# A change to a kernel

A Trainium2 kernel in raw Bass. Each change is traced through the code before it is run; then its result is given, and at the end why.

## The inputs

The reference program's inputs, by name, type and shape:

~~~text
L0_attn_hidden_states: float32 [2, 512, 512]
L0_attn_in_proj_w: float32 [18560, 512]
L0_attn_conv_w: float32 [10240, 1, 4]
L0_attn_conv_b: float32 [10240]
L0_attn_dt_bias: float32 [128]
L0_attn_A_log: float32 [128]
L0_attn_D: float32 [128]
L0_attn_norm_weight: float32 [8192]
L0_attn_out_proj_w: float32 [512, 8192]
L0_ffn_W_base: float32 [512, 512]
L0_ffn_b_base: float32 [512]
L0_ffn_W_router: float32 [8, 512]
L0_ffn_A: float32 [8, 16, 512]
L0_ffn_B: float32 [8, 512, 16]
~~~

## The kernel

This version passes the check below. Parts that the changes do not touch are left out, as marked.

~~~python
from contextlib import ExitStack
import concourse.bass as bass
from concourse import mybir
F32 = mybir.dt.float32
F32R = mybir.dt.float32r
ACT = mybir.ActivationFunctionType
ALU = mybir.AluOpType
AX_X = mybir.AxisListType.X
P = 128
def preln_mamba2_moe_kernel(nc, x_d, wmain_d, wbc_d, wdt_d, par_d, bcpar_d, head_d, wo_d,
                            wbase_d, bbase_d, wrouter_d, lora_a_d, lora_b_d, out_d):
    NB, NT = x_d.shape[0], x_d.shape[1]
    T = NT * P
    HID = x_d.shape[3]
    KC = HID // P
    NTILE = wmain_d.shape[0]
    NG = wbc_d.shape[0]
    NR = NTILE // NG
    NH = 2 * NTILE
    HD = 64
    NE = wrouter_d.shape[2]
    RANK = P // NE
# ... lines 23 to 27 left out
    with ExitStack() as ctx:
# ... lines 29 to 34 left out
        xacc = sb("xacc", [P, NB, NT, HID])
        xhi = sb("xhi", [P, KC, T], F32R)
        xlo = sb("xlo", [P, KC, T], F32R)
        c_res = sb("c_res", [P, NG, T])
        b_res = sb("b_res", [P, NG, NT, P])
# ... lines 40 to 42 left out
        a_hi = sb("a_hi", [P, NT, NH], F32R)
        a_lo = sb("a_lo", [P, NT, NH])
# ... lines 45 to 52 left out
        a_neg = sb("a_neg", [P, 1])
        wdt_hi = sb("wdt_hi", [P, KC, NH], F32R)
        wdt_lo = sb("wdt_lo", [P, KC, NH], F32R)
        ident = sb("ident", [P, P])
        ones = sb("ones", [P, P])
        upto = sb("upto", [P, P])
        after = sb("after", [P, P])
# ... lines 60 to 62 left out
        whi = sb("whi", [P, 2, 2, KC, P], F32R)
        wlo = sb("wlo", [P, 2, 2, KC, P], F32R)
# ... lines 65 to 68 left out
        seg_hi = sb("seg_hi", [P, 2, 2, NT, P], F32R)
        seg_lo = sb("seg_lo", [P, 2, 2, NT, P], F32R)
        u = sb("u", [P, T])
        th = sb("th", [P, T])
        thg = sb("thg", [P, T])
        hs = sb("hs", [P, 2, T])
        sg = sb("sg", [P, 2, T])
        ex = sb("ex", [P, 2, NT, P])
        m_t = sb("m_t", [P, 2, 2, NT, P])
        sdo = sb("sdo", [P, 2, NS * P])
        x_dt = sb("x_dt", [P, NT, P])
# ... lines 80 to 86 left out
        sq = sb("sq", [P, T])
# ... lines 88 to 93 left out
        mean = sb("mean", [P, NB, NT])
        var_eps = sb("var_eps", [P, NB, NT])
        rstd = sb("rstd", [P, NB, NT])
        red = sb("red", [P, 8, NB * NT])
# ... lines 98 to 115 stand in the diff
        u_c, th_c = y1, thg
        exp_acs_d = nc.dram_tensor("exp_acs_scratch", [NH, T], F32, kind="Internal").ap()
        acc = [psum(f"acc{t}") for t in range(NT)]
        bank_a, bank_b, bank_c, bank_d = psum("bank_a"), psum("bank_b"), psum("bank_c"), psum("bank_d")
        def chunks(bank, lo=0, hi=NT):
            return bank[:, lo * P:hi * P].rearrange("p (c l) -> p c l", l=P)
        def heads_of(table, r, g, hi=NT):
            return table[:].rearrange("p c (r i g) -> p r c i g", r=NR, i=2)[:, r, 0:hi, :, g]
        def per_channel(cols, n):
# ... lines 125 to 131 stand in the diff
            "w_in0 w_in1 wo_in0 wo_in1 w_hi w_lo seg_rhs wo_scaled wo_hi wo_lo "
# ... lines 133 to 142 stand in the diff
                eng.sem_inc(s[name], 1)
        class Tile:
            def __init__(self, b, it, n):
                self.g, self.q, self.r = n % NG, n % 2, it + n // NG
                self.before = (b * NTILE + it * NG) + n
                self.n = it * NG + n
                self.pair = (b * (NTILE // 2) + it * (NG // 2)) + n // 2
                self.group = (b * NR + it) + n // NG
            def has_before(self, k=1):
                return not isinstance(self.n, int) or self.n >= k
        def done(eng, name, tile, k=1, each=1):
            eng.wait_ge(s[name], tile.before * each + (k + CREDIT.get(name, 0)))
        def steps(eng, b, step):
            def at(it, n, inside):
# ... lines 157 to 163 stand in the diff
                    at(it, n, True)
            for n in range((NR - 1) * NG + 2, NTILE + 1):
                at(0, n, False)
        def bc_steps(eng, b, step):
# ... lines 168 to 192 stand in the diff
                def bc(gp, g, h, j, half):
                    if gp is None:
                        return
                    if j >= 1:
                        sp.wait_ge(s["bc_lo"], b * NG + g)
                        sp.wait_ge(s["bc_hi"], b * NG + g)
                    sp.dma_start(wraw[:, (j + 1) % 2, :], wbc_d[gp]).then_inc(s[f"bc_in{(j + 1) % 2}"], 16)
# ... lines 200 to 207 left out
                def step(tp, ta, tb, tc):
                    if tp and not (isinstance(tp.n, int) and tp.n < 2):
                        sp.wait_ge(s["w_hi"], tp.before - 1)
                        sp.wait_ge(s["w_lo"], tp.before - 1)
                        sp.dma_start(wraw[:, tp.q, :], wmain_d[tp.n]).then_inc(s[f"w_in{tp.q}"], 16)
                    if tb:
                        if tb.has_before(2):
                            sp.wait_ge(s["wo_scaled"], tb.before - 1 + 1)
                        sp.dma_start(woraw[:, tb.q, :], wo_d[tb.n]).then_inc(s[f"wo_in{tb.q}"], 16)
                    if ta:
                        if ta.has_before(2):
                            done(sp, "y_off", ta, -1)
                        by_head = exp_acs_d.rearrange("(r i g) t -> r i g t", i=2, g=NG)
                        for i in range(2):
                            row = by_head[ta.r, i, ta.g, P:T] if isinstance(ta.r, int) else \
                                by_head[bass.ds(ta.r, 1), i, ta.g, P:T][0]
                            sp.dma_start(sdo[i * HD:(i + 1) * HD, ta.q, :], row.unsqueeze(0).to_broadcast([HD, NS * P]))\
# ... lines 225 to 232 stand in the diff
            for n, (row, t) in enumerate(FFN_ORDER):
                sp.wait_ge(s["f_add"], n + 1)
                sp.dma_start(out_d[row, t], xacc[:, row, t, :]).then_inc(s["out_done"], 16)
            sp.wait_ge(s["out_done"], 16 * NT * NB)
        @block.gpsimd
        def _(pool):
# ... lines 239 to 243 left out
            for e in range(NE):
                last = v.memset(rank8[:, e:e + 1], float(NE - e))
# ... lines 246 to 259 left out
            with pool.Fori(0, NB) as b:
                def bc(gp, g, h, j, half):
# ... lines 262 to 265 left out
                    if j >= 1:
                        pool.wait_ge(s["bc_pe"], (b * NG + g) * 2)
                    v.tensor_tensor(wlo[:, o].rearrange("p a k c -> p (a k c)"), wraw[:, o, :],
# ... lines 269 to 275 stand in the diff
                            done(pool, "y_sq", tc)
                            done(pool, "sq_acc", tc, 0)
                            v.tensor_tensor(sqacc[:], sqacc[:], sq[:], ALU.add).then_inc(s["sq_acc"], 1)
                        else:
                            done(pool, "y_sq", tc)
                            pool.sem_inc(s["sq_acc"], 1)
                    if tp:
# ... lines 283 to 288 stand in the diff
                        if tp.has_before(2):
                            done(pool, "seg_pe", tp, -2, 2)
                        for i in range(2):
                            for table, dst in ((a_hi[:].bitcast(F32), seg_hi), (a_lo[:], seg_lo)):
                                col = table.rearrange("p c (r i g) -> p r c i g", r=NR, i=2)[:, tp.r, :, i, tp.g]
                                v.tensor_tensor(dst[:, tp.q, i], upto[:].unsqueeze(1).to_broadcast([P, NT, P]),
                                                col.unsqueeze(2).to_broadcast([P, NT, P]),
                                                ALU.mult).then_inc(s["seg_rhs"], 1)
                    if tc and tc.g == NG - 1:
                        pool.wait_ge(s["ms_done"], tc.group + 1)
                        v.tensor_tensor(rms[:], ms[:], neg_half[:, 0:NT], ALU.pow).then_inc(s["rms_done"], 1)
# ... lines 300 to 308 stand in the diff
            credit(act, "y_hi", "y_sq", "wo_scaled")
            act.wait_ge(s["consts_in"], 64)
            v.activation(a_neg[:], head[:, 1:2], ACT.Exp).then_inc(s["wdt_ready"], 1)
            v.activation(wdt_hi[:], wdt_raw, ACT.Copy).then_inc(s["wdt_ready"], 1)
            with act.Fori(0, NB) as b:
                for t in range(NT):
# ... lines 315 to 324 stand in the diff
                    v.activation(a_tok[:], chunks(acc[0]), ACT.Copy).then_inc(s["dt_tables"], 1)
                    v.activation(a_hi[:], chunks(acc[0]), ACT.Copy).then_inc(s["dt_tables"], 1)
                    act.wait_ge(s["dt_sums"], b * 3 + 3)
                    v.activation(exp_acs[:], bank_d[:], ACT.Exp).then_inc(s["dt_done"], 1)
                    v.activation(decay[:], chunks(acc[1]), ACT.Exp).then_inc(s["dt_done"], 1)
                    v.activation(chunk_decay[:], chunks(bank_c), ACT.Exp).then_inc(s["dt_done"], 1)
                def bc(gp, g, h, j, half):
# ... lines 332 to 340 left out
                    if g is not None:
                        banks = BC_BANKS[j % 2]
                        for k, dst in ((0, u), (1, u_c)):
                            act.wait_ge(s["bc_pe"], (b * NG + g) * 2 + (k + 1))
                            if j >= 1:
                                act.wait_ge(s["bc_silu"], (b * NG + g) * 2 + (k - 1))
# ... lines 347 to 360 stand in the diff
                        if ta.has_before():
                            done(act, "silu", ta, 0)
                        hp = hpar[:, bass.ds(ta.n, 1), :]
                        v.activation(u[:], bank_a[:], ACT.Identity, scale=hp[:, 0, TAP3:TAP3 + 1],
                                     bias=hp[:, 0, BIAS:BIAS + 1]).then_inc(s["u0"], 1)
                    if tc:
# ... lines 367 to 375 left out
                        else:
                            if tc.g > 1:
                                done(act, "sq_acc", tc, 0)
                            elif tc.has_before(2):
                                act.wait_ge(s["sq_acc"], tc.before - 1 + 1)
                            v.activation(sq[:], yg[:], ACT.Square).then_inc(s["y_sq"], 1)
                    if tp:
# ... lines 383 to 388 stand in the diff
                        done(act, "conv", ta, 3, 3)
                        v.activation(th[:], u[:], ACT.Tanh).then_inc(s["tanh_h"], 1)
                        done(act, "gate_pe", ta)
                        if ta.has_before():
                            done(act, "sgate", ta, 0)
                        v.activation(thg[:], bank_c[:], ACT.Tanh, scale=0.5).then_inc(s["tanh_g"], 1)
# ... lines 395 to 398 left out
                    if tb:
# ... lines 400 to 407 left out
                        v.activation(wohi[:], wop[:], ACT.Copy).then_inc(s["wo_hi"], 1)
                    if ta:
                        done(act, "seg_pe", ta, 2, 2)
# ... lines 411 to 428 stand in the diff
            credit(dve, "y_lo", "group_done")
            dve.wait_ge(s["consts_in"], 64)
            v.tensor_scalar(hpar[:], par[:, :, 0:5], 0.5, None, ALU.mult)
# ... lines 432 to 434 left out
            dve.wait_ge(s["wdt_ready"], 3)
            v.tensor_scalar(a_neg[:], a_neg[:], -1.0, None, ALU.mult).then_inc(s["wdt_ready"], 1)
# ... lines 437 to 442 stand in the diff
                even, odd = stats[:, :, :, 1], stats[:, :, :, 4]
                v.tensor_tensor(mv[:, 0], even, odd, ALU.add)
                v.tensor_tensor(mv[:, 1], even, odd, ALU.subtract)
                v.tensor_tensor(mv[:, 2], stats[:, :, :, 2], stats[:, :, :, 5], ALU.add).then_inc(s["ln_agg"], 1)
                dve.wait_ge(s["ln_agg"], m * 3 + 1)
                v.tensor_scalar(mean[:], mv[:, 0], 0.5, None, ALU.mult)
                v.scalar_tensor_tensor(out=mv[:, 3], in0=mv[:, 1], scalar=0.25, in1=mv[:, 1],
                                       op0=ALU.mult, op1=ALU.mult).then_inc(s["ln_agg"], 1)
                dve.wait_ge(s["ln_agg"], m * 3 + 2)
                v.scalar_tensor_tensor(out=mv[:, 4], in0=mv[:, 2], scalar=1.0 / HID, in1=mv[:, 3],
                                       op0=ALU.mult, op1=ALU.add).then_inc(s["ln_agg"], 1)
# ... lines 454 to 460 stand in the diff
                    v.tensor_scalar(xn[:, t, :], xacc[:, b, t, :], mean[:, b, t:t + 1], rstd[:, b, t:t + 1],
                                    ALU.subtract, ALU.mult).then_inc(s["ln_xn"], 1)
                for t in range(NT):
                    dve.wait_ge(s["ln_hi"], b * NT + (t + 1))
                    v.tensor_tensor(xlo[:, :, t * P:(t + 1) * P], chunks(acc[t], 0, KC),
# ... lines 466 to 474 stand in the diff
                                             op0=ALU.mult, op1=ALU.min), 2)
# ... lines 476 to 493 stand in the diff
                        for lag in range(1, 4):
                            for k, dst in ((0, u), (1, u_c)):
                                if lag == 1:
                                    dve.wait_ge(s["bc_u0"], (b * NG + g) * 2 + (k + 1))
                                else:
                                    dve.wait_ge(s["bc_conv"], (b * NG + g) * 6 + (2 * lag - 3 + k))
                                hp = hbcpar[:, bass.ds(g * 2 + k, 1), :]
                                v.scalar_tensor_tensor(out=dst[:, lag:T], in0=banks[k][:, 0:T - lag],
# ... lines 502 to 507 stand in the diff
                                        ALU.mult).then_inc(s["bc_g_done"], 1)
                    if g is not None:
                        for k, (src, t_src, dst) in enumerate(((u, th, hs[:, j % 2, :]), (u_c, th_c, c_res[:, g, :]))):
# ... lines 511 to 534 left out
                def join_group(tiles):
                    for t in tiles:
                        v.scalar_tensor_tensor(out=xacc[:, b, t, :], in0=acc[t][:], scalar=rms[:, t:t + 1],
                                               in1=xacc[:, b, t, :], op0=ALU.mult, op1=ALU.add)\
                            .then_inc(s["group_done"], 1)
                def step(tp, ta, tb, tc):
# ... lines 541 to 560 left out
                    if tc:
                        done(dve, "y_hi", tc)
                        if tc.has_before():
# ... lines 564 to 576 stand in the diff
                        done(dve, "tanh_g", ta)
                        v.scalar_tensor_tensor(out=sg[:, ta.q, :], in0=thg[:], scalar=1.0, in1=bank_c[:],
                                               op0=ALU.add, op1=ALU.mult).then_inc(s["sgate"], 1)
# ... lines 580 to 582 left out
                        v.tensor_tensor(m_t[:, ta.q, 0], ex[:, 0], g_res[:, ta.g], ALU.mult).then_inc(s["mdone"], 1)
# ... lines 584 to 604 left out
                        v.tensor_tensor(m_t[:, ta.q, 1], ex[:, 1], g_res[:, ta.g], ALU.mult).then_inc(s["mdone"], 1)
# ... lines 606 to 617 left out
                phase_end(dve, b, 1)
            layernorm(1)
            for row in range(NB):
# ... lines 621 to 633 stand in the diff
            fchain(v.reduce_sum(red[:, 1], picks[:, 1], AX_X), 4)
            fchain(v.reciprocal(red[:, 2], red[:, 1]), 5)
            fchain(v.tensor_tensor(picks[:, 3], picks[:, 1], wide(2), ALU.mult), 6)
# ... lines 637 to 648 left out
            v.reciprocal(red[:, 0], red[:, 7]).then_inc(s["f_v"], 1)
            v.tensor_tensor(picks[:, 9], picks[:, 4], wide(3), ALU.mult)
            fchain(v.tensor_tensor(picks[:, 10], picks[:, 7], wide(5), ALU.mult), 20)
# ... lines 652 to 664 stand in the diff
            for n, (row, t) in enumerate(FFN_ORDER):
                dve.wait_ge(s["f_base"], n + 1)
                dve.wait_ge(s["f_out"], n + 1)
                v.tensor_tensor(xacc[:, row, t, :], xacc[:, row, t, :], FFN_BANKS[row][t][:], ALU.add)\
                    .then_inc(s["f_add"], 1)
        @block.tensor
        def _(pe):
            v = nc.tensor
            credit(pe, "out_pe", "ssq_pe")
            def split_product(out, lhi, llo, rhi, rlo, start=True, stop=True):
                terms = [(lhi, rhi), (lhi, rlo), (llo, rhi)]
                for k in range(KC):
                    for j, (a, c) in enumerate(terms):
                        last = v.matmul(out, a(k), c(k), start=start and k == 0 and j == 0,
                                        stop=stop and k == KC - 1 and j == 2)
                return last
            def project(bank, w_hi, w_lo):
                return split_product(bank[:], w_hi, w_lo, lambda k: xhi[:, k, :], lambda k: xlo[:, k, :])
            def transposes(src, dst):
                for k in range(4):
                    last = v.transpose(dst[:, k * P:(k + 1) * P], src[:, k * P:(k + 1) * P], ident[:])
# ... lines 686 to 688 left out
            with pe.Fori(0, NB) as b:
                for t in range(NT):
                    pe.wait_ge(s["ln_xn"], b * NT + (t + 1))
# ... lines 692 to 701 stand in the diff
                        last = v.matmul(bank_d[:, c * P:(c + 1) * P], a_tok[:, c, :], upto[:], start=True, stop=True)
                    last.then_inc(s["dt_sums"], 1)
                    a_flat = a_tok[:].rearrange("p c h -> p (c h)")
                    v.matmul(acc[1][:], after[:], a_flat, start=True, stop=True).then_inc(s["dt_sums"], 1)
                    v.matmul(bank_c[:], ones[:], a_flat, start=True, stop=True).then_inc(s["dt_sums"], 1)
                def bc(gp, g, h, j, half):
                    if g is not None:
                        pe.wait_ge(s["bc_lo"], b * NG + (g + 1))
                        if j >= 2:
                            pe.wait_ge(s["bc_conv"], (b * NG + (g - 1)) * 6)
                        for k, bank in enumerate(BC_BANKS[j % 2]):
                            project(bank, lambda kc: whi[:, j % 2, k, kc, :],
# ... lines 714 to 729 stand in the diff
                                cc = c_res[:, h, c * P:(c + 1) * P]
                            else:
                                cc = c_res[:].rearrange("p g (c l) -> p g c l", l=P)[:, h, c, :]
                            last = v.matmul(bank_d[:, c * P:(c + 1) * P], hs[:, o, c * P:(c + 1) * P], cc,
                                            start=True, stop=True)
                        last.then_inc(s["bc_g"], 1)
                bc_steps(pe, b, bc)
                phase_end(pe, b, 0)
                def segment_sums(ta, i):
                    last = None
                    for k, rhs in enumerate((seg_hi, seg_lo)):
# ... lines 741 to 755 stand in the diff
                            done(pe, "y_off", tb, 0)
                        for c in range(NS):
                            last = v.matmul(bank_b[:, c * P:(c + 1) * P], b_res[:, tb.g, c, :], x_dec[:, c, :],
                                            start=True, stop=True)
                        last.then_inc(s["state_pe"], 1)
                    if ta:
                        if ta.has_before():
                            done(pe, "x_dt_done", ta, 0)
                        project(bank_c, lambda k: whi[:, ta.q, 0, k, :], lambda k: wlo[:, ta.q, 0, k, :])\
                            .then_inc(s["gate_pe"], 1)
                        done(pe, "seg_rhs", ta, 4, 4)
# ... lines 767 to 772 stand in the diff
                        for t in range(NT):
                            tok = slice(t * P, (t + 1) * P)
                            if tc.g == 0 and tc.has_before():
                                pe.wait_ge(s["group_done"], tc.group * NT + (t + 2 - NT))
                            v.matmul(acc[t][:], yhi[:, tok], wohi[:], start=tc.g == 0, stop=False)
# ... lines 778 to 794 stand in the diff
                            done(pe, "sgate", ta)
                        for t in range(NT):
                            last = v.matmul(bank_c[:, t:t + 1], sqacc[:, t * P:(t + 1) * P], ones[:, 0:1],
                                            start=True, stop=True)
                        last.then_inc(s["ssq_pe"], 1)
# ... lines 800 to 802 left out
                    if tb:
                        done(pe, "state_done", tb, 2 * NS - 1, 2 * NS - 1)
                        for c in range(1, NT):
                            last = v.matmul(bank_b[:, c * P:(c + 1) * P], state[:, c - 1, :],
                                            c_res[:, tb.g, c * P:(c + 1) * P], start=True, stop=True)
                        last.then_inc(s["yoff_pe"], 1)
                    if ta:
# ... lines 810 to 814 left out
                        transposes(hs[:, ta.q, :], bank_c).then_inc(s["tr_pe"], 1)
                steps(pe, b, step)
                phase_end(pe, b, 1)
            for row in range(NB):
                for t in range(NT):
# ... lines 820 to 858 stand in the diff
    f = {k[3:]: np.asarray(v) for k, v in inputs.items()}
    HID, NH, HD, NR, NG, N = 512, 128, 64, 8, 8, 128
    inter = NH * HD
# ... lines 862 to 872 left out
    conv = np.concatenate([f["attn_conv_w"][:, 0, :], f["attn_conv_b"][:, None]], axis=1)
# ... lines 874 to 876 left out
    bc = conv[inter:].reshape(2, NG, N, 5).transpose(2, 1, 0, 3).reshape(N, 2 * NG, 5)
# ... lines 878 to 883 left out
    return dict(
# ... lines 885 to 887 left out
        lora_b=f["ffn_B"].transpose(0, 2, 1).reshape(-1, HID),
# ... lines 889 to 904 left out
~~~

## The check

Each version is built for the chip and then run in the instruction-level simulator with its race detector on. The run must end, and the outputs must be finite and agree with the reference within bounds. A version can fail by a data race, a semaphore race, a deadlock, NaN or inf, wrong values, a read of memory that it has not written, or a refusal by the build. The simulator fills memory that was never written with NaN and refuses most reads of bytes that still belong to an earlier tile.

## Change 1, to the kernel above

~~~diff
--- before.py
+++ after.py
@@ -98,18 +98,21 @@
         xn = m_t[:].rearrange("p q i c l -> p (q i c l)").rearrange("p (t d) -> p t d", t=NT)
         ffn = c_res[:].rearrange("p g t -> p (g t)")
         w_base = ffn[:, 0:KC * HID].rearrange("p (k o) -> p k o", k=KC)
-        lora_a = ffn[:, 2048:2048 + KC * P].rearrange("p (k o) -> p k o", k=KC)
-        lora_b = ffn[:, 2560:2560 + HID]
-        b_base = ffn[:, 3072:3072 + HID]
-        w_router = ffn[:, 3584:3584 + KC * NE].rearrange("p (k o) -> p k o", k=KC)
+        SMALL = P + NE
+        w_small = ffn[:, 2048:2048 + KC * SMALL].rearrange("p (k o) -> p k o", k=KC)
+        lora_b = ffn[:, 2592:2592 + HID]
+        b_base = ffn[:, 3104:3104 + HID]
+        w_base_hi = whi[:].rearrange("p q a k c -> p (q a k c)").rearrange("p (k o) -> p k o", k=KC)
+        w_base_lo = wlo[:].rearrange("p q a k c -> p (q a k c)").rearrange("p (k o) -> p k o", k=KC)
         spare = g_res[:].rearrange("p g c l -> p (g c l)")
         ffn_xn = [xn, spare[:, 0:NT * HID].rearrange("p (t d) -> p t d", t=NT)]
         ffn_xt = [wraw[:].rearrange("p q (k t) -> p (q k) t", t=T),
                   spare[:, NT * HID:2 * NT * HID].rearrange("p (k t) -> p k t", t=T)]
         picks = b_res[:].rearrange("p g c l -> p (g c l)")[:, 0:12 * NB * NT * NE]\
             .rearrange("p (a t e) -> p a t e", a=12, e=NE)
-        comb_x = ex
-        comb_t = [u, th]
+        ffn_xhi = [xhi[:], seg_hi[:].rearrange("p q i c l -> p (q i) (c l)")]
+        ffn_xlo = [xlo[:], seg_lo[:].rearrange("p q i c l -> p (q i) (c l)")]
+        hw = ex[:].rearrange("p i c l -> p (i c) l")
         hw_t = [y1, sq]
         wdt_raw = u[:].rearrange("p (k h) -> p k h", k=KC)
         dt_t, a_t = sqacc, yg
@@ -125,7 +128,7 @@
             return cols.unsqueeze(3).to_broadcast([P, n, 2, HD])
         s = {k: sem(k) for k in (
             "consts_in consts_pool consts_ready wdt_ready "
-            "x_in phase "
+            "x_in0 x_in1 phase "
             "ln_stats ln_agg ln_var ln_rstd ln_xn ln_tr ln_hi ln_lo "
             "dt_pe dt_v dt_act dt_tr dt_tables dt_sums dt_done "
             "bc_in0 bc_in1 bc_hi bc_lo bc_pe bc_u0 bc_conv bc_th bc_silu bc_tr bc_g bc_b_done bc_g_done "
@@ -133,10 +136,12 @@
             "hs_pe gate_pe seg_pe tr_pe state_pe ydiag_pe yoff_pe out_pe ssq_pe "
             "u0 conv tanh_h tanh_g silu sgate exp_seg mdone exp_acs_out sdo_in0 sdo_in1 x_dt_done x_dec_done state_done "
             "y_skip y_off y_sum y_gated y_hi y_lo y_sq sq_acc ms_done rms_done group_done "
-            "ffn_in f_xn f_tr f_xt f_router f_lora f_base f_combt f_ct f_hw f_out f_v f_act f_add out_done").split()}
+            "ffn_in f_whi f_wlo f_xn f_tr f_xt f_xhi f_xlo f_small f_base f_hw f_hwt f_ht f_out f_v f_act f_add out_done").split()}
         BC_BANKS = [(bank_a, bank_b), (acc[2], acc[3])]
         FFN_ORDER = [(row, t) for row in reversed(range(NB)) for t in range(NT)]
         FFN_BANKS = [acc, [bank_a, bank_b, bank_c, bank_d]]
+        small_banks = [(lo, min(lo + 3, NB * NT), acc[lo // 3][:, 0:(min(lo + 3, NB * NT) - lo) * SMALL]
+                        .rearrange("p (t o) -> p t o", o=SMALL)) for lo in range(0, NB * NT, 3)]
         CREDIT = dict(out_pe=1, y_hi=1, y_sq=1, y_lo=1, sq_acc=1, ssq_pe=1, group_done=1, wo_scaled=1, phase=1)
         def credit(eng, *names):
             for name in names:
@@ -157,7 +162,7 @@
                 def tile(k):
                     return Tile(b, it, n + k) if inside or 0 <= n + k < NTILE else None
                 step(tile(2), tile(1), tile(0), tile(-1))
-            for n in range(-2, 2):
+            for n in range(-1, 2):
                 at(0, n, False)
             with eng.Fori(0, NR - 1) as it:
                 for n in range(2, NG + 2):
@@ -168,25 +173,26 @@
             half = b * (NG // 2)
             step(0, None, None, -1, half)
             step(1, 0, None, 0, half)
-            step(2, 1, 0, 1, half + 1)
+            step(2, 1, None, 1, half + 1)
+            step(3, 2, 0, 2, half + 1)
             with eng.Fori(0, (NG - 4) // 2) as it:
-                for j in (2, 3):
-                    step(it * 2 + (j + 1), it * 2 + j, it * 2 + (j - 1), j, (half + it) + (j + 1) // 2)
-            step(NG - 1, NG - 2, NG - 3, NG - 2, half + (NG - 1) // 2)
-            step(None, NG - 1, NG - 2, NG - 1, half)
-            step(None, None, NG - 1, NG, half)
+                for j in (3, 4):
+                    step(it * 2 + (j + 1), it * 2 + j, it * 2 + (j - 2), j, (half + it) + (j + 1) // 2)
+            step(None, NG - 1, NG - 3, NG - 1, half)
+            step(None, None, NG - 2, NG, half)
+            step(None, None, NG - 1, NG + 1, half)
         def phase_end(eng, b, k):
             eng.drain().then_inc(s["phase"], 1)
             eng.wait_ge(s["phase"], (b * 2 + k) * 4 + 5)
         block = ctx.enter_context(nc.Block())
         @block.sync
         def _(sp):
+            sp.dma_start(xacc[:, 0], x_d[0].rearrange("t p d -> p t d")).then_inc(s["x_in0"], 16)
             sp.dma_start(par[:], par_d).then_inc(s["consts_in"], 16)
             sp.dma_start(bcpar[:], bcpar_d).then_inc(s["consts_in"], 16)
             sp.dma_start(head[:], head_d).then_inc(s["consts_in"], 16)
             sp.dma_start(wdt_raw, wdt_d).then_inc(s["consts_in"], 16)
-            for row in range(NB):
-                sp.dma_start(xacc[:, row], x_d[row].rearrange("t p d -> p t d")).then_inc(s["x_in"], 16)
+            sp.dma_start(xacc[:, 1], x_d[1].rearrange("t p d -> p t d")).then_inc(s["x_in1"], 16)
             credit(sp, "phase")
             with sp.Fori(0, NB) as b:
                 sp.wait_ge(s["phase"], b * 8 + 1)
@@ -225,8 +231,8 @@
                                 .then_inc(s[f"sdo_in{ta.q}"], 16)
                 steps(sp, b, step)
             sp.wait_ge(s["phase"], NB * 8 + 1)
-            sp.dma_start(w_router, wrouter_d).then_inc(s["ffn_in"], 16)
-            sp.dma_start(lora_a, lora_a_d).then_inc(s["ffn_in"], 16)
+            sp.dma_start(w_small[:, :, P:SMALL], wrouter_d).then_inc(s["ffn_in"], 16)
+            sp.dma_start(w_small[:, :, 0:P], lora_a_d).then_inc(s["ffn_in"], 16)
             sp.dma_start(w_base, wbase_d).then_inc(s["ffn_in"], 16)
             sp.dma_start(lora_b, lora_b_d).then_inc(s["ffn_in"], 16)
             sp.dma_start(b_base, bbase_d).then_inc(s["ffn_in"], 16)
@@ -269,7 +275,6 @@
                                     whi[:, o].rearrange("p a k c -> p (a k c)").bitcast(F32),
                                     ALU.subtract).then_inc(s["bc_lo"], 1)
                 bc_steps(pool, b, bc)
-                phase_end(pool, b, 0)
                 def step(tp, ta, tb, tc):
                     if tc:
                         if tc.g:
@@ -283,6 +288,8 @@
                         done(pool, "w_hi", tp)
                         if tp.has_before(2):
                             done(pool, "gate_pe", tp, -1)
+                        elif tp.n == 0:
+                            pool.wait_ge(s["bc_pe"], (b * NG + (NG - 1)) * 2)
                         v.tensor_tensor(wlo[:, tp.q].rearrange("p a k c -> p (a k c)"), wraw[:, tp.q, :],
                                         whi[:, tp.q].rearrange("p a k c -> p (a k c)").bitcast(F32),
                                         ALU.subtract).then_inc(s["w_lo"], 1)
@@ -300,9 +307,13 @@
                     if tb:
                         done(pool, "wo_hi", tb)
                         v.tensor_tensor(wolo[:], wop[:], wohi[:].bitcast(F32), ALU.subtract).then_inc(s["wo_lo"], 1)
+                step(Tile(b, 0, 0), None, None, None)
+                phase_end(pool, b, 0)
                 steps(pool, b, step)
                 phase_end(pool, b, 1)
             layernorm(1)
+            pool.wait_ge(s["f_whi"], 1)
+            v.tensor_tensor(w_base_lo, w_base, w_base_hi.bitcast(F32), ALU.subtract).then_inc(s["f_wlo"], 1)
         @block.scalar
         def _(act):
             v = nc.scalar
@@ -315,10 +326,11 @@
                     act.wait_ge(s["ln_tr"], b * NT + (t + 1))
                     v.activation(xhi[:, :, t * P:(t + 1) * P], chunks(acc[t], 0, KC), ACT.Copy).then_inc(s["ln_hi"], 1)
                 def softplus():
-                    act.wait_ge(s["dt_v"], b * 13 + 2)
+                    act.wait_ge(s["dt_v"], b * 11 + 2)
                     v.activation(ex[:, 0], a_t[:].rearrange("p (c l) -> p c l", l=P), ACT.Exp).then_inc(s["dt_act"], 1)
-                    act.wait_ge(s["dt_v"], b * 13 + 4)
+                    act.wait_ge(s["dt_v"], b * 11 + 4)
                     v.activation(x_dt[:], ex[:, 1], ACT.Ln).then_inc(s["dt_act"], 1)
+                def dt_tables():
                     act.wait_ge(s["dt_tr"], b * 2 + 1)
                     v.activation(dt_tok[:], chunks(acc[1]), ACT.Copy).then_inc(s["dt_tables"], 1)
                     act.wait_ge(s["dt_tr"], b * 2 + 2)
@@ -347,14 +359,16 @@
                             hp = hbcpar[:, bass.ds(g * 2 + k, 1), :]
                             v.activation(dst[:], banks[k][:], ACT.Identity, scale=hp[:, 0, TAP3:TAP3 + 1],
                                          bias=hp[:, 0, BIAS:BIAS + 1]).then_inc(s["bc_u0"], 1)
+                    if j == 0:
+                        dt_tables()
+                    if h is not None:
+                        act.wait_ge(s["bc_tr"], b * NG + (h + 1))
+                        v.activation(b_res[:, h], chunks(bank_c), ACT.Copy).then_inc(s["bc_b_done"], 1)
+                    if g is not None:
                         for k, (src, dst) in enumerate(((u, th), (u_c, th_c))):
                             act.wait_ge(s["bc_conv"], (b * NG + g) * 6 + (k + 5))
                             v.activation(dst[:], src[:], ACT.Tanh).then_inc(s["bc_th"], 1)
-                    if h is not None:
-                        act.wait_ge(s["bc_tr"], b * NG + (h + 1))
-                        v.activation(b_res[:, h], chunks(bank_c), ACT.Copy).then_inc(s["bc_b_done"], 1)
                 bc_steps(act, b, bc)
-                phase_end(act, b, 0)
                 def step(tp, ta, tb, tc):
                     if ta:
                         done(act, "hs_pe", ta)
@@ -383,6 +397,8 @@
                         act.wait_ge(s[f"w_in{tp.q}"], (tp.pair + 1) * 16)
                         if tp.has_before(2):
                             done(act, "gate_pe", tp, -1)
+                        elif tp.n == 0:
+                            act.wait_ge(s["bc_pe"], (b * NG + (NG - 1)) * 2)
                         v.activation(whi[:, tp.q].rearrange("p a k c -> p (a k c)"), wraw[:, tp.q, :],
                                      ACT.Copy).then_inc(s["w_hi"], 1)
                     if ta:
@@ -411,18 +427,22 @@
                         if ta.has_before():
                             done(act, "mdone", ta, 0, 2)
                         v.activation(ex[:, 1], chunks(bank_d), ACT.Exp).then_inc(s["exp_seg"], 1)
+                step(Tile(b, 0, 0), None, None, None)
+                phase_end(act, b, 0)
                 steps(act, b, step)
                 phase_end(act, b, 1)
-            for row in range(NB):
-                for t in range(NT):
-                    act.wait_ge(s["f_tr"], row * NT + t + 1)
-                    v.activation(ffn_xt[row][:, :, t * P:(t + 1) * P], chunks(FFN_BANKS[row][t], 0, KC),
-                                 ACT.Copy).then_inc(s["f_xt"], 1)
+            for n in range(NB * NT):
+                row, t = divmod(n, NT)
+                act.wait_ge(s["f_tr"], n + 1)
+                v.activation(ffn_xt[row][:, :, t * P:(t + 1) * P], chunks(FFN_BANKS[row][t], 0, KC),
+                             ACT.Copy).then_inc(s["f_xt"], 1)
+            act.wait_ge(s["ffn_in"], 80)
+            v.activation(w_base_hi, w_base, ACT.Copy).then_inc(s["f_whi"], 1)
             act.wait_ge(s["f_v"], 3)
             v.activation(picks[:, 1], picks[:, 0], ACT.Exp).then_inc(s["f_act"], 1)
-            for row in range(NB):
-                act.wait_ge(s["f_combt"], row + 1)
-                v.activation(comb_t[row][:], acc[(0, 3)[row]][:], ACT.Copy).then_inc(s["f_ct"], 1)
+            for n, row in enumerate(reversed(range(NB))):
+                act.wait_ge(s["f_hwt"], n + 1)
+                v.activation(hw_t[row][:], (acc[3], acc[0])[n][:], ACT.Copy).then_inc(s["f_ht"], 1)
         @block.vector
         def _(dve):
             v = nc.vector
@@ -437,6 +457,8 @@
             v.tensor_tensor(wdt_lo[:], wdt_raw, wdt_hi[:].bitcast(F32), ALU.subtract).then_inc(s["wdt_ready"], 1)
             def layernorm(m):
                 for row in range(NB):
+                    if m == 0:
+                        dve.wait_ge(s[f"x_in{row}"], 16)
                     for t in range(NT):
                         v.bn_stats(stats[:, row, t, :], xacc[:, row, t, :]).then_inc(s["ln_stats"], 1)
                 dve.wait_ge(s["ln_stats"], (m + 1) * NT * NB)
@@ -454,7 +476,6 @@
                 dve.wait_ge(s["ln_agg"], m * 3 + 3)
                 v.tensor_scalar(var_eps[:], mv[:, 4], EPS, None, ALU.add).then_inc(s["ln_var"], 1)
                 dve.wait_ge(s["ln_rstd"], m + 1)
-            dve.wait_ge(s["x_in"], 16 * NB)
             layernorm(0)
             with dve.Fori(0, NB) as b:
                 for t in range(NT):
@@ -466,9 +487,9 @@
                                     xhi[:, :, t * P:(t + 1) * P].bitcast(F32), ALU.subtract).then_inc(s["ln_lo"], 1)
                 def chain(ins, k):
                     ins.then_inc(s["dt_v"], 1)
-                    dve.wait_ge(s["dt_v"], b * 13 + k)
+                    dve.wait_ge(s["dt_v"], b * 11 + k)
                 z, up, ln = (a.rearrange("p c l -> p (c l)") for a in (ex[:, 0], ex[:, 1], x_dt[:]))
-                pos, rcp = sg[:, 0, :], sg[:, 1, :]
+                pos, inv, lost = sg[:, 0, :], sg[:, 1, :], sq[:]
                 dve.wait_ge(s["dt_pe"], b + 1)
                 chain(v.tensor_scalar(dt_t[:], acc[0][:], head[:, 0:1], None, ALU.add), 1)
                 chain(v.scalar_tensor_tensor(out=a_t[:], in0=dt_t[:], scalar=-1.0, in1=dt_t[:],
@@ -476,18 +497,14 @@
                 v.tensor_scalar(pos, dt_t[:], 0.0, None, ALU.max).then_inc(s["dt_v"], 1)
                 dve.wait_ge(s["dt_act"], b * 2 + 1)
                 chain(v.tensor_scalar(up, z, 1.0, None, ALU.add), 4)
-                chain(v.tensor_scalar(a_t[:], up, -1.0, 1e-30, ALU.add, ALU.max), 5)
-                v.reciprocal(rcp, a_t[:]).then_inc(s["dt_v"], 1)
-                chain(v.scalar_tensor_tensor(out=sq[:], in0=up, scalar=1.0, in1=z,
-                                             op0=ALU.is_equal, op1=ALU.mult), 7)
-                v.tensor_tensor(pos, pos, sq[:], ALU.add).then_inc(s["dt_v"], 1)
+                v.scalar_tensor_tensor(out=lost, in0=up, scalar=-1.0, in1=z,
+                                       op0=ALU.add, op1=ALU.subtract).then_inc(s["dt_v"], 1)
+                chain(v.tensor_scalar(inv, z, -0.5, 1.0, ALU.mult, ALU.add), 6)
+                chain(v.tensor_tensor(lost, lost, inv, ALU.mult), 7)
+                chain(v.tensor_tensor(pos, pos, lost, ALU.subtract), 8)
                 dve.wait_ge(s["dt_act"], b * 2 + 2)
-                chain(v.tensor_tensor(ln, ln, z, ALU.mult), 9)
-                chain(v.tensor_tensor(ln, ln, rcp, ALU.mult), 10)
-                chain(v.tensor_tensor(dt_t[:], ln, pos, ALU.add), 11)
-                chain(v.tensor_scalar(a_t[:], dt_t[:], a_neg[:, 0:1], None, ALU.mult), 12)
-                dve.wait_ge(s["dt_tables"], b * 3 + 3)
-                v.tensor_tensor(a_lo[:], chunks(acc[0]), a_hi[:].bitcast(F32), ALU.subtract).then_inc(s["dt_v"], 1)
+                chain(v.tensor_tensor(dt_t[:], ln, pos, ALU.add), 9)
+                v.tensor_scalar(a_t[:], dt_t[:], a_neg[:, 0:1], None, ALU.mult).then_inc(s["dt_v"], 1)
                 def bc(gp, g, h, j, half):
                     if g is not None:
                         banks = BC_BANKS[j % 2]
@@ -502,6 +519,10 @@
                                                        scalar=hp[:, 0, TAP3 - lag:TAP3 - lag + 1],
                                                        in1=dst[:, lag:T], op0=ALU.mult, op1=ALU.add)\
                                     .then_inc(s["bc_conv"], 1)
+                    if j == 0:
+                        dve.wait_ge(s["dt_tables"], b * 3 + 3)
+                        v.tensor_tensor(a_lo[:], chunks(acc[0]), a_hi[:].bitcast(F32), ALU.subtract)\
+                            .then_inc(s["dt_v"], 1)
                     if h is not None:
                         dve.wait_ge(s["bc_g"], b * NG + (h + 1))
                         v.tensor_tensor(g_res[:, h], chunks(bank_d), upto[:].unsqueeze(1).to_broadcast([P, NT, P]),
@@ -564,13 +585,16 @@
                             done(dve, "out_pe", tc, 0)
                         v.tensor_tensor(ylo[:], yg[:], yhi[:].bitcast(F32), ALU.subtract).then_inc(s["y_lo"], 1)
                         if tc.g == 0 and tc.has_before():
-                            join_group(range(NT // 2, NT))
+                            join_group([2])
                     if tb:
                         carry(tb, 2)
                     if ta:
                         tap(ta, 2)
                     if ta:
                         tap(ta, 3)
+                    if tc and tc.g == 0 and tc.has_before():
+                        join_group([3])
+                    if ta:
                         done(dve, "tanh_h", ta)
                         v.scalar_tensor_tensor(out=hs[:, ta.q, :], in0=th[:], scalar=1.0, in1=u[:],
                                                op0=ALU.add, op1=ALU.mult).then_inc(s["silu"], 1)
@@ -621,13 +645,26 @@
                 for t in range(NT):
                     v.tensor_scalar(ffn_xn[row][:, t, :], xacc[:, row, t, :], mean[:, row, t:t + 1],
                                     rstd[:, row, t:t + 1], ALU.subtract, ALU.mult).then_inc(s["f_xn"], 1)
+            for n in range(NB * NT):
+                row, t = divmod(n, NT)
+                dve.wait_ge(s["f_tr"], n + 1)
+                v.tensor_copy(ffn_xhi[row][:, :, t * P:(t + 1) * P], chunks(FFN_BANKS[row][t], 0, KC))\
+                    .then_inc(s["f_xhi"], 1)
+            for n, (row, t) in enumerate(FFN_ORDER):
+                dve.wait_ge(s["f_xt"], row * NT + t + 1)
+                dve.wait_ge(s["f_xhi"], row * NT + t + 1)
+                tok = slice(t * P, (t + 1) * P)
+                v.tensor_tensor(ffn_xlo[row][:, :, tok], ffn_xt[row][:, :, tok],
+                                ffn_xhi[row][:, :, tok].bitcast(F32), ALU.subtract).then_inc(s["f_xlo"], 1)
             def fchain(ins, k):
                 ins.then_inc(s["f_v"], 1)
                 dve.wait_ge(s["f_v"], k)
             def wide(k):
                 return red[:, k].unsqueeze(2).to_broadcast([P, NB * NT, NE])
-            dve.wait_ge(s["f_router"], 1)
-            fchain(v.tensor_copy(picks[:, 2], acc[0][:, 0:NB * NT * NE].rearrange("p (t e) -> p t e", e=NE)), 1)
+            dve.wait_ge(s["f_small"], 1)
+            for lo, hi, products in small_banks:
+                last = v.tensor_copy(picks[:, 2, lo:hi], products[:, :, P:SMALL])
+            fchain(last, 1)
             fchain(v.reduce_max(red[:, 0], picks[:, 2], AX_X), 2)
             fchain(v.tensor_tensor(picks[:, 0], picks[:, 2], wide(0), ALU.subtract), 3)
             dve.wait_ge(s["f_act"], 1)
@@ -652,13 +689,11 @@
             fchain(v.tensor_tensor(picks[:, 11], picks[:, 9], picks[:, 10], ALU.add), 21)
             fchain(v.scalar_tensor_tensor(out=picks[:, 2], in0=picks[:, 11], scalar=SCALING, in1=wide(0),
                                           op0=ALU.mult, op1=ALU.mult), 22)
-            fchain(v.tensor_copy(comb_x[:].rearrange("p b t (e k) -> p (b t e) k", k=RANK),
-                                 picks[:, 2].rearrange("p t e -> p (t e)").unsqueeze(2)
-                                 .to_broadcast([P, NB * NT * NE, RANK])), 23)
-            for row in range(NB):
-                dve.wait_ge(s["f_ct"], row + 1)
-                dve.wait_ge(s["f_lora"], row + 1)
-                v.tensor_tensor(hw_t[row][:], acc[1 + row][:], comb_t[row][:], ALU.mult).then_inc(s["f_hw"], 1)
+            for lo, hi, products in small_banks:
+                v.tensor_tensor(hw[:, lo:hi].rearrange("p t (e k) -> p t e k", k=RANK),
+                                products[:, :, 0:P].rearrange("p t (e k) -> p t e k", k=RANK),
+                                picks[:, 2, lo:hi].unsqueeze(3).to_broadcast([P, hi - lo, NE, RANK]),
+                                ALU.mult).then_inc(s["f_hw"], 1)
             dve.wait_ge(s["ffn_in"], 80)
             for row, t in FFN_ORDER:
                 v.tensor_tensor(xacc[:, row, t, :], xacc[:, row, t, :], b_base, ALU.add).then_inc(s["f_out"], 1)
@@ -692,10 +727,14 @@
                     transposes(xn[:, t, :], acc[t]).then_inc(s["ln_tr"], 1)
                 pe.wait_ge(s["ln_lo"], (b + 1) * NT)
                 project(acc[0], lambda k: wdt_hi[:, k, :], lambda k: wdt_lo[:, k, :]).then_inc(s["dt_pe"], 1)
+                def project_hs(ta):
+                    done(pe, "w_lo", ta)
+                    project(bank_a, lambda k: whi[:, ta.q, 1, k, :], lambda k: wlo[:, ta.q, 1, k, :])\
+                        .then_inc(s["hs_pe"], 1)
                 def dt_tables():
-                    pe.wait_ge(s["dt_v"], b * 13 + 11)
+                    pe.wait_ge(s["dt_v"], b * 11 + 9)
                     transposes(dt_t[:], acc[1]).then_inc(s["dt_tr"], 1)
-                    pe.wait_ge(s["dt_v"], b * 13 + 12)
+                    pe.wait_ge(s["dt_v"], b * 11 + 10)
                     transposes(a_t[:], acc[0]).then_inc(s["dt_tr"], 1)
                     pe.wait_ge(s["dt_tables"], b * 3 + 2)
                     for c in range(NT):
@@ -714,16 +753,19 @@
                                     lambda kc: wlo[:, j % 2, k, kc, :]).then_inc(s["bc_pe"], 1)
                     if j == 1:
                         dt_tables()
+                    if j == NG + 1:
+                        pe.wait_ge(s["bc_conv"], (b * NG + (NG - 1)) * 6)
+                        project_hs(Tile(b, 0, 0))
                     if h is not None:
-                        o = (j - 1) % 2
+                        o = j % 2
                         pe.wait_ge(s["bc_silu"], (b * NG + h) * 2 + 1)
-                        if j == 1:
+                        if j == 2:
                             pe.wait_ge(s["dt_done"], b * 3 + 3)
                         else:
                             pe.wait_ge(s["bc_b_done"], b * NG + h)
                         transposes(hs[:, o, :], bank_c).then_inc(s["bc_tr"], 1)
                         pe.wait_ge(s["bc_silu"], (b * NG + h) * 2 + 2)
-                        if j > 1:
+                        if j > 2:
                             pe.wait_ge(s["bc_g_done"], b * NG + h)
                         for c in range(NT):
                             if isinstance(h, int):
@@ -741,15 +783,21 @@
                         last = v.matmul(bank_d[:], after_r[:], rhs[:, ta.q, i].rearrange("p c l -> p (c l)"),
                                         start=k == 0, stop=k == 1)
                     last.then_inc(s["seg_pe"], 1)
+                def y_diag(tb):
+                    done(pe, "mdone", tb, 2, 2)
+                    done(pe, "x_dt_done", tb)
+                    for c in range(NT):
+                        for i in range(2):
+                            last = v.matmul(bank_a[i * HD:(i + 1) * HD, c * P:(c + 1) * P],
+                                            x_dt[:, c, i * HD:(i + 1) * HD], m_t[:, tb.q, i, c, :],
+                                            start=True, stop=True)
+                    last.then_inc(s["ydiag_pe"], 1)
                 def step(tp, ta, tb, tc):
-                    if ta:
-                        done(pe, "w_lo", ta)
-                        if ta.has_before():
-                            if ta.has_before(2):
-                                done(pe, "y_skip", ta, -1)
-                            done(pe, "conv", ta, 0, 3)
-                        project(bank_a, lambda k: whi[:, ta.q, 1, k, :], lambda k: wlo[:, ta.q, 1, k, :])\
-                            .then_inc(s["hs_pe"], 1)
+                    if ta and ta.has_before():
+                        if ta.has_before(2):
+                            done(pe, "y_skip", ta, -1)
+                        done(pe, "conv", ta, 0, 3)
+                        project_hs(ta)
                     if tb:
                         done(pe, "x_dec_done", tb)
                         if tb.has_before():
@@ -767,6 +815,9 @@
                         if ta.has_before():
                             done(pe, "exp_seg", ta, 0, 2)
                         segment_sums(ta, 0)
+                    if tb and not ta:
+                        done(pe, "y_skip", tb, 0)
+                        y_diag(tb)
                     if tc:
                         done(pe, "wo_lo", tc)
                         done(pe, "y_lo", tc)
@@ -778,17 +829,9 @@
                             v.matmul(acc[t][:], yhi[:, tok], wolo[:], start=False, stop=False)
                             last = v.matmul(acc[t][:], ylo[:, tok], wohi[:], start=False, stop=tc.g == NG - 1)
                         last.then_inc(s["out_pe"], 1)
-                    if tb:
-                        done(pe, "mdone", tb, 2, 2)
-                        done(pe, "x_dt_done", tb)
-                        if ta:
-                            done(pe, "conv", ta, 3, 3)
-                        for c in range(NT):
-                            for i in range(2):
-                                last = v.matmul(bank_a[i * HD:(i + 1) * HD, c * P:(c + 1) * P],
-                                                x_dt[:, c, i * HD:(i + 1) * HD], m_t[:, tb.q, i, c, :],
-                                                start=True, stop=True)
-                        last.then_inc(s["ydiag_pe"], 1)
+                    if tb and ta:
+                        done(pe, "conv", ta, 3, 3)
+                        y_diag(tb)
                     if tc and tc.g == NG - 1:
                         done(pe, "sq_acc", tc)
                         if ta:
@@ -820,39 +863,39 @@
                     pe.wait_ge(s["f_xn"], row * NT + t + 1)
                     transposes(ffn_xn[row][:, t, :], FFN_BANKS[row][t]).then_inc(s["f_tr"], 1)
             pe.wait_ge(s["ffn_in"], 80)
-            pe.wait_ge(s["f_xt"], NT * NB)
-            for row in range(NB):
+            pe.wait_ge(s["f_xhi"], NT * NB)
+            for lo, hi, products in small_banks:
+                for n in range(lo, hi):
+                    row, t = divmod(n, NT)
+                    pe.wait_ge(s["f_xt"], n + 1)
+                    for k in range(KC):
+                        last = v.matmul(products[:, n - lo], ffn_xt[row][:, k, t * P:(t + 1) * P],
+                                        w_small[:, k, :], start=k == 0, stop=k == KC - 1)
+            last.then_inc(s["f_small"], 1)
+            def base(row, t):
+                tok = slice(t * P, (t + 1) * P)
+                split_product(FFN_BANKS[row][t][:], lambda k: ffn_xhi[row][:, k, tok], lambda k: ffn_xlo[row][:, k, tok],
+                              lambda k: w_base_hi[:, k, :], lambda k: w_base_lo[:, k, :], stop=False)
+            def experts(row, t):
+                v.matmul(FFN_BANKS[row][t][:], hw_t[row][:, t * P:(t + 1) * P], lora_b, start=False, stop=True)\
+                    .then_inc(s["f_base"], 1)
+            pe.wait_ge(s["f_wlo"], 1)
+            for t in range(NT):
+                pe.wait_ge(s["f_xlo"], t + 1)
+                base(1, t)
+            for n, row in enumerate(reversed(range(NB))):
+                pe.wait_ge(s["f_hw"], len(small_banks))
                 for t in range(NT):
-                    at = (row * NT + t) * NE
-                    for k in range(KC):
-                        last = v.matmul(acc[0][:, at:at + NE], ffn_xt[row][:, k, t * P:(t + 1) * P],
-                                        w_router[:, k, :], start=k == 0, stop=k == KC - 1)
-            last.then_inc(s["f_router"], 1)
-            for row in range(NB):
-                for k in range(KC):
-                    last = v.matmul(acc[1 + row][:], lora_a[:, k, :], ffn_xt[row][:, k, :],
-                                    start=k == 0, stop=k == KC - 1)
-                last.then_inc(s["f_lora"], 1)
-            def base(row):
-                for t in range(NT):
-                    for k in range(KC):
-                        v.matmul(FFN_BANKS[row][t][:], ffn_xt[row][:, k, t * P:(t + 1) * P], w_base[:, k, :],
-                                 start=k == 0, stop=False)
-            def experts(row):
-                pe.wait_ge(s["f_hw"], row + 1)
-                for t in range(NT):
-                    v.matmul(FFN_BANKS[row][t][:], hw_t[row][:, t * P:(t + 1) * P], lora_b, start=False, stop=True)\
-                        .then_inc(s["f_base"], 1)
-            base(1)
-            pe.wait_ge(s["f_v"], 23)
-            for row in range(NB):
-                for t in range(NT):
-                    last = v.transpose(acc[(0, 3)[row]][:, t * P:(t + 1) * P], comb_x[:, row, t, :], ident[:])
-                last.then_inc(s["f_combt"], 1)
-            experts(1)
-            pe.wait_ge(s["f_ct"], NB)
-            base(0)
-            experts(0)
+                    last = v.transpose((acc[3], acc[0])[n][:, t * P:(t + 1) * P], hw[:, row * NT + t, :], ident[:])
+                last.then_inc(s["f_hwt"], 1)
+            pe.wait_ge(s["f_ht"], 1)
+            for t in range(NT):
+                experts(1, t)
+            pe.wait_ge(s["f_ht"], NB)
+            pe.wait_ge(s["f_xlo"], NT * NB)
+            for t in range(NT):
+                base(0, t)
+                experts(0, t)
 _OUTS = [((2, 4, 128, 512), "float32")]
 def _layout(inputs):
     import numpy as np
~~~

### Trace

1. Hunks in order.
 - Views: `w_small`, `w_base_hi/lo` over whi/wlo, `ffn_xhi/xlo` over xhi/xlo and seg_hi/seg_lo, `hw` over ex.
 - Semaphores: x_in is split into x_in0 and x_in1; f_whi, f_wlo, f_xhi, f_xlo, f_small, f_hwt, f_ht are new; `small_banks` sits in acc[0..2].
 - `steps`: the prologue is cut from -2 to -1.
 - `bc_steps`: h lags g by two, and j now reaches NG+1.
 - sync: x loads reordered; router and lora_a go into w_small.
 - gpsimd and scalar: `step(Tile(b, 0, 0), None, None, None)` before `phase_end(.., 0)`, with a bc_pe wait for tile 0; act's `dt_tables` is split off and its tanh moves behind the h block.
 - vector: softplus is rewritten with 11 dt_v counts, a_lo moves to j == 0, the group join is split, FFN splits are added.
 - tensor: `project_hs(Tile(b, 0, 0))` at j == NG + 1, o = j % 2, y_diag is moved, the FFN is reordered.

2. Does the new `bc_steps` visit every group, with NG = 8? The calls give (gp,g,h,j) = (0,-,-,-1), (1,0,-,0), (2,1,-,1), (3,2,0,2). The loop with it = 0 gives (4,3,1,3), (5,4,2,4), and with it = 1 (6,5,3), (7,6,4). The tail is (-,7,5,7), (-,-,6,8), (-,-,7,9). Each of gp, g and h runs 0..7 once. The half values for gp = 4 and 5 are half+2, for 6 and 7 half+3, which count each slot's loads rightly. Coverage holds.

3. Does DVE's silu write of `hs[:, j % 2, :]` for g = 2 overwrite hs of h = 0, which has the same slot, before PE has read it? At j = 2 DVE first passes `dve.wait_ge(s["bc_g"], b * NG + (h + 1))`. PE increments bc_g on matmuls issued behind the transposes of that h, and the TensorE page of the Trainium skill says matmuls complete in program order. Both reads of hs are then over, so this closes.

4. The dt_v count: chain 1, chain 2, pos 3, up 4, lost 5, inv 6, lost*inv 7, pos 8, dt_t 9, a_t 10, a_lo 11. PE waits for 9 and 10, act for 2 and 4, all with stride 11. The counts agree. Numerically, lost = (up-1)-z and inv = 1-z/2; for small z, up is 1 and lost is -z, so pos grows by z, as log1p needs. At z = 1 inv is 0.5, equal to 1/(1+z). The sign and the ends are right.

5. Does the j == 0 split stall? Act issues u0 for g = 0, then `dt_tables`, which waits for dt_tr. PE reaches `dt_tables()` at j = 1, after projecting g = 1 into acc[2] and acc[3]; that needs bc_lo of g = 1, which belongs to the conversion of gp = 1 at step j = 0. The exact place of the call of softplus stands in lines left out. DVE finishes conv of g = 0, then waits for dt_tables 3, then does silu; act does tanh after its tables. No cycle shows in the printed waits.

6. Pool's early step reads a_hi and a_lo for tile 0 before the barrier. It waits for w_hi, which act produces behind its a_hi write, and for bc_pe at (b*8+7)*2, which PE reaches after bc_conv waits that DVE satisfies behind a_lo. The same count covers whi/wlo slot 0, last read for g = 6. Slot reuse is ordered.

7. Who loads wraw for tile 0? The sync `step` skips n < 2, so lines 200 to 207, left out, hold it or its equivalent. Their wait cannot be seen, and nothing is concluded from it.

8. Now the early projection on PE. At j = 9 (g is None, h = 7) the PE body runs in this order: `if j == NG + 1:`, bc_conv wait, `project_hs(Tile(b, 0, 0))`, and only then `if h is not None:` with `transposes(hs[:, o, :], bank_c).then_inc(s["bc_tr"], 1)`. The bank_a condition is fine: bc_conv at 42 for b = 0 means that g = 0..6 are done. `project_hs` starts with `done(pe, "w_lo", ta)`. For b = 0, tile 0: before = 0, k = 1, and w_lo has no entry in CREDIT, so PE waits for w_lo >= 1.

9. Where does w_lo get its first increment? Only from pool's `step`, first called as `step(Tile(b, 0, 0), None, None, None)` after `bc_steps(pool, b, bc)`. That instruction stands behind `done(pool, "w_hi", tp)`, so w_hi >= 1. Pool itself can get there: its bc part needs only bc_hi and bc_pe, both reachable, since PE has projected g = 7 by then.

10. Where does w_hi get its first increment? From act's `step(Tile(b, 0, 0), None, None, None)`, which follows `bc_steps(act, b, bc)` in program order. The last act bc call is j = 9 with h = 7, which issues `act.wait_ge(s["bc_tr"], b * NG + (h + 1))`, that is bc_tr >= 8 for b = 0.

11. How high is bc_tr when PE stands at the w_lo wait? PE increments it once per h: h = 0 at j = 2, h = 6 at j = 8, giving 7. The eighth comes at j = 9, behind `project_hs`. So PE waits for w_lo >= 1, pool for w_hi >= 1, act for bc_tr >= 8, and the only producer of the eighth bc_tr is PE behind its own wait. Could a credit break the ring? `credit(act, ...)` names y_hi, y_sq, wo_scaled; `credit(pe, ...)` names out_pe and ssq_pe; none of these three semaphores is in CREDIT. Could another printed instruction raise w_hi? None does. DVE meanwhile stops at bc_g >= 8, also behind PE. The ring is closed whatever the timing, in the first trip b = 0.

12. Remaining places, briefly. Small-table sizes: 4*136 = 544, so w_small ends at 2592, where lora_b starts, and b_base at 3104..3616 fits in 4096 columns. small_banks hold 3*136 = 408 columns each, under 512. hw_t is filled from acc[3] and acc[0]; acc[0] is overwritten only after the f_hw wait for all three readers. The whi/wlo views hold 2*2*4*128 = 2048 columns, equal to KC*HID. Join [2] then [3] keeps the group_done order. No earlier fault appears here, and all the FFN work lies behind the stall.

13. Weighing: the ring of steps 8 to 11 is certain on every schedule and is met before the first phase barrier. Nothing found earlier is a race or a build refusal. The forecast is that the kernel hangs in the first batch trip, with PE, pool and act each waiting for the next.

Verdict before the run: it deadlocks (chance of passing: 3 in 100).

### Result

The version deadlocked.

~~~text
DeadlockException: Deadlock detected!
simulate(): machine quiescent with 31 timeline(s) still parked — deadlock:
  core 0 I-1398: parked on SemWait { wait: SyncWait { sync_type: semaphore, id: 131, ant_name: Some("bc_tr"), wait_mode: sem_ge_reg, wait_value: None, wait_reg: Some("Activation_tmp_1395") }, receive_overhead_ns: 8 }
  core 0 I-140: parked on SemWait { wait: SyncWait { sync_type: semaphore, id: 139, ant_name: Some("w_hi"), wait_mode: sem_ge_reg, wait_value: None, wait_reg: Some("SP_tmp_137") }, receive_overhead_ns: 0 }
  core 0 I-2875: parked on SemWait { wait: SyncWait { sync_type: semaphore, id: 132, ant_name: Some("bc_g"), wait_mode: sem_ge_reg, wait_value: None, wait_reg: Some("DVE_tmp_2872") }, receive_overhead_ns: 7 }
  core 0 I-5094: parked on SemWait { wait: SyncWait { sync_type: semaphore, id: 140, ant_name: Some("w_lo"), wait_mode: sem_ge_reg, wait_value: None, wait_reg: Some("PE_tmp_5091") }, receive_overhead_ns: 29 }
[cut]
~~~

## Trying a fix

Steps 8 to 11 found this fault: PE is parked on `w_lo`, the scalar engine on `bc_tr` and DVE on `bc_g`. The printed part of the cut message shows no pool wait. The repair must let PE issue group 7's transposes and products before `project_hs(Tile(b, 0, 0))`.

~~~diff
--- before.py
+++ after.py
@@ -754,7 +754,4 @@
                     if j == 1:
                         dt_tables()
-                    if j == NG + 1:
-                        pe.wait_ge(s["bc_conv"], (b * NG + (NG - 1)) * 6)
-                        project_hs(Tile(b, 0, 0))
                     if h is not None:
                         o = j % 2
@@ -776,4 +773,7 @@
                                             start=True, stop=True)
                         last.then_inc(s["bc_g"], 1)
+                    if j == NG + 1:
+                        pe.wait_ge(s["bc_conv"], (b * NG + (NG - 1)) * 6)
+                        project_hs(Tile(b, 0, 0))
                 bc_steps(pe, b, bc)
                 phase_end(pe, b, 0)
~~~

PE raises `bc_tr` and `bc_g` to 8 before it waits for `w_lo`, so the scalar engine can leave `bc_steps`, raise `w_hi`, and pool can raise `w_lo`. The projection still precedes the phase barrier, and no count changes. `bank_a` keeps its `bc_conv` guard. The main risk is a fault in the reordered main loop or the FFN, which the stall hid; their printed waits look complete, so a pass is the likelier outcome. Chance of passing: 80 in 100.

The patched version failed with a data race.

~~~text
PsumBankConflict: PSUM bank conflict (core 0): Activation READ(acc0) and the earlier DVE READ(acc0) both use PSUM bank 0, partitions 0-31, and nothing orders them: the earlier instruction is DVE instruction #2738 and engine Activation is only synchronized with DVE instructions through #2730. Two engines may not access one 2048-byte PSUM bank within the same 32-partition quadrant at the same time, reads included and whether or not their bytes overlap (here partitions 0-127 on DVE and 0-127 on Activation): the bank is one single-ported RAM per partition and the hardware does not arbitrate. On trn2 the NEFF runs to completion and NRT reports TRAINIUM_NC_ERROR_TYPE_PSUM_COLLISION (NRT_EXEC_COMPLETED_WITH_ERR, code 1004), a colliding read can return corrupted data and a colliding Activation or DVE write is mostly dropped; measured for every pairing of a PE write, an Activation read or write and a DVE read or write in one block, clean across quadrants and across banks. Order the two with a semaphore wait, or put them on different banks. (neuron-cc's scheduler fences such pairs, in a pass c
~~~

### A second try, on top of the first

The first fault is gone; a fault that its deadlock hid now shows. The message, cut at its end, names `Activation READ(acc0)` and DVE #2738, with Activation ordered only through DVE #2730. Counting code back, the eight `ffn_xn` writes fit #2730 to #2737; the first copy into `ffn_xhi` is then #2738. PE's first transpose waits for `f_xn` 1, and both readers wait only for `f_tr` 1: the scalar copy into `ffn_xt` and the added DVE `tensor_copy`, both from `acc[0]`. All eight banks of `FFN_BANKS` have this pair. Each pair needs an order. One DVE wait for `f_xt` at `n + 1` gives it to all eight, and the scalar engine can already read the next bank while DVE reads this one.

~~~diff
--- before.py
+++ after.py
@@ -649,4 +649,5 @@
                 row, t = divmod(n, NT)
                 dve.wait_ge(s["f_tr"], n + 1)
+                dve.wait_ge(s["f_xt"], n + 1)
                 v.tensor_copy(ffn_xhi[row][:, :, t * P:(t + 1) * P], chunks(FFN_BANKS[row][t], 0, KC))\
                     .then_inc(s["f_xhi"], 1)
~~~

The wait puts each DVE read behind the scalar read of the same bank. It closes no ring: the first eight `f_xt` increments need only `f_tr`, which needs the `ffn_xn` writes that DVE issued earlier. PE writes these banks again only behind `f_xhi` at 8 and the matching `f_xt`. The later shared banks are handed over by `f_small`, `f_hw`, `f_hwt` and `f_ht`. Wrong values, not compared until the end, are the remaining risk. Chance of passing: 86 in 100.

The patched version passed the check.

The run confirms that both patches together pass; it was not on a chip. The last patch cures the collision. It gives up only a DVE copy starting before or beside the scalar copy of its bank, the latter of which PSUM forbids. An ACT wait for `f_xhi` at `n + 1` in its place would also do. The first try's "must" is too strong: an ACT conversion of tile 0 ahead of its `bc_tr` wait would also open the ring.

## Why change 1 failed

The deciding rule comes from the code: each engine's waits stand in its program order, and the ring has no other producer. A chip would hang as well. The older kernel had no early `project_hs` before the phase barrier.

The second fault falls under another rule. The PSUM page of the Trainium skill calls it a collision when two engines use one bank and quadrant at once, reads included. Before the change only the scalar engine read the outputs of the FFN transposes.

The trace in hindsight. Steps 8 to 11 decided the first result. The recounts of bc_conv 42, seven bc_tr, stride 11 and 544 columns hold. Step 12 has one slip: with NB * NT = 8 the small banks take 3, 3 and 2 tiles, so 408 columns is the size of the first two and the third holds 272. All stay under 512, so its conclusion on size stands.

Step 12 missed the collision in the FFN, which the hang hid until the ring was opened. The first try missed it too: the printed FFN waits were not complete, since none ordered the two readers.

Step 6 closes the a_lo read through DVE issue order, with no direct dt_v 11 wait; the patched version passed the race detector with that order. Steps 5 and 7 rested partly on left-out lines for softplus and the tile 0 load. The pass shows that neither place stalls or races in the simulator.

To carry over. When work of the next phase is pulled ahead of the last step of a loop on one engine, follow its wait through every producer's program order, and check that none of them first waits for what that last step has yet to issue. When a change adds a PSUM read on another engine, see that it is ordered against the other engines' accesses to the same bank and quadrant, reads included.
